# A change to a kernel

A Trainium2 kernel in Tile for eight cores. Each change is traced through the code before it is run; then its result is given, and at the end why.

## The inputs

From the reference program:

~~~python
kernel_name = 'mk_conv_attn_hybrid_d2_conv_nchw128_f0d9c6'
~~~

The reference program's inputs, by name, type and shape, before any split over the cores:

~~~text
x: bfloat16 [4, 128, 64, 64]
L0_conv_Wq: bfloat16 [64, 128]
L0_conv_sq: bfloat16 [64]
L0_conv_bq: bfloat16 [64]
L0_conv_Wk: bfloat16 [64, 128]
L0_conv_sk: bfloat16 [64]
L0_conv_bk: bfloat16 [64]
L0_conv_Wvg: bfloat16 [256, 128]
L0_conv_svg: bfloat16 [256]
L0_conv_bvg: bfloat16 [256]
L0_conv_Wp: bfloat16 [128, 128]
L0_conv_sp: bfloat16 [128]
L0_conv_bp: bfloat16 [128]
L1_attn_W: bfloat16 [128, 128]
L1_attn_b: bfloat16 [128]
L1_ffn_W: bfloat16 [128, 128]
L1_ffn_V: bfloat16 [128, 128]
L1_ffn_gamma: bfloat16 [128]
L1_ffn_beta: bfloat16 [128]
~~~

## The kernel

This version passes the check below. Parts that the changes do not touch are left out, as marked.

~~~python
import contextlib
import ml_dtypes
import numpy as np
import concourse.bass as bass
import concourse.tile as tile
from concourse import mybir
from concourse.libnrt import (
    PhysicalAddress,
    get_dma_mask_from_physical,
    logical_to_physical_core_id,
)
F32 = mybir.dt.float32
BF = mybir.dt.bfloat16
AF = mybir.ActivationFunctionType
ALU = mybir.AluOpType
GROUPS = [list(range(8))]
P = 128
NARMS = 512
SHIFT_B = 64.0
WARM = 6
LCH = 4
SUM_LO = 1e-30
SUM_HI = 1e30
VV_MAX = 1.25
def input_shard_spec():
    return {}
def _target(arm, rank, limit=16):
    lg = arm.logical - arm.logical % 8 + rank
    phys = logical_to_physical_core_id(lg, arm.node_id_4, trn_type="TRN2")
    mask = get_dma_mask_from_physical(arm.pa.phys, phys)
    engines = [e for e in range(16) if mask >> e & 1][:limit]
    assert len(engines) == limit
    pa = PhysicalAddress.from_phys(phys, node_id=arm.node_id_4)
    return pa.pnc, pa.rid, sum(1 << e for e in engines)
def fallback(tc, x, out, *, wqT, wkT, wvgT, wpT, w1, w2, vT, rowt, qk4, ones_bf, mhalf, consts, ident_bf, identg, gam, bet):
    nc = tc.nc
    v, a, pe, gp = nc.vector, nc.scalar, nc.tensor, nc.gpsimd
    X = mybir.AxisListType.X
    ident = consts[:, 0:128]
    with contextlib.ExitStack() as st:
# ... lines 41 to 44 left out
        t2T = big.tile([P, 4, 4096], F32, name="f_t2T")
        x2T = big.tile([P, 4, 4096], BF, name="f_x2T")
        bst = big.tile([P, 128, 6], F32, name="f_bst")
        w2T = big.tile([P, P], BF, name="f_w2T")
        def psum(dt=F32):
            return pss.tile([P, 512 if dt == F32 else 1024], dt, name="fs", tag="fs")
        def rsqrt(dst, var, eps):
            v.tensor_scalar(out=dst, in0=var, scalar1=eps, scalar2=None, op0=ALU.add)
            gp.tensor_tensor(out=dst, in0=dst, in1=mhalf[:, 0:1], op=ALU.pow)
        def layer_norm(src, dst):
            s6 = wk_.tile([P, 6], F32, name="fs6")
            mv = wk_.tile([P, 2], F32, name="fmv")
            rs = wk_.tile([P, 1], F32, name="frs")
            v.bn_stats(out=s6[:], in_=src)
            v.bn_aggr(out=mv[:], in_=s6[:])
            rsqrt(rs[:], mv[:, 1:2], 1e-5)
            v.tensor_scalar(out=dst, in0=src, scalar1=mv[:, 0:1], scalar2=rs[:], op0=ALU.subtract, op1=ALU.mult)
        def transposed(src, dst):
            t = psum(BF)
            pe.transpose(out=t[:, 0:128], in_=src, identity=ident_bf[:])
            v.tensor_copy(out=dst, in_=t[:, 0:128])
        def attend(q, keys, vals):
            m8 = wk_.tile([P, 8], F32, name="fm8")
            for c in range(8):
                s = psum()
                pe.matmul(s[:], lhsT=q, rhs=keys[:, c * 512 : (c + 1) * 512], start=True, stop=True)
                v.tensor_reduce(out=m8[:, c : c + 1], in_=s[:], axis=X, op=ALU.max)
            nm = wk_.tile([P, 1], F32, name="fnm")
            v.tensor_reduce(out=nm[:], in_=m8[:], axis=X, op=ALU.max)
            v.tensor_scalar(out=nm[:], in0=nm[:], scalar1=-1.0, scalar2=None, op0=ALU.mult)
            o = pso.tile([P, 512], F32, name="fo", tag="fo")
            for c in range(8):
                s = psum()
                pe.matmul(s[:], lhsT=q, rhs=keys[:, c * 512 : (c + 1) * 512], start=True, stop=True)
                p = wk_.tile([P, 512], BF, name="fp")
# ... lines 80 to 83 left out
                pT = wk_.tile([P, 512], BF, name="fpT")
                v.tensor_copy(out=pT[:], in_=t[:, 0:512])
                for k in range(4):
                    pe.matmul(
                        o[:, 0:129], lhsT=pT[:, k * 128 : (k + 1) * 128], rhs=vals[:, c * 4 + k, 0:129],
                        start=(c == 0 and k == 0), stop=(c == 7 and k == 3),
                    )
            oc = wk_.tile([P, 129], F32, name="foc")
            v.tensor_copy(out=oc[:], in_=o[:, 0:129])
            r = wk_.tile([P, 1], F32, name="fr")
# ... lines 94 to 96 left out
        with tc.sbuf_pool(name="fbat", bufs=1) as bat:
            xk = bat.tile([P, 4096], BF, name="f_x")
            xn = bat.tile([P, 4096], BF, name="f_xn")
            q2T = xn
            qf = bat.tile([P, 4096], BF, name="f_q")
            kf = bat.tile([P, 4096], BF, name="f_k")
            va = bat.tile([P, 32, 132], BF, name="f_v")
            ga = bat.tile([P, 32, P], BF, name="f_g")
            t1 = bat.tile([P, 32, P], F32, name="f_t1")
            xl = bat.tile([P, 32, 132], BF, name="f_xl")
            gst = bat.tile([P, 8, 6], F32, name="f_gst")
            gm = bat.tile([P, 8], F32, name="f_gm")
            v.memset(va[:], 1.0)
            v.memset(xl[:], 1.0)
            with tc.For_i(0, 4, 1) as b:
# ... lines 112 to 133 left out
                for t in range(32):
# ... lines 135 to 138 left out
                    tmp = wk_.tile([P, P], BF, name="ftmp")
                    a.activation(tmp[:], s[:, 128:256], AF.Tanh, scale=0.5)
                    v.tensor_scalar(out=ga[:, t, :], in0=tmp[:], scalar1=0.25, scalar2=0.25, op0=ALU.mult, op1=ALU.add)
                with tc.For_i(0, 32, 1) as qt:
                    oc, r = attend(qf[0:64, bass.ds(qt * 128, 128)], kf[0:64, :], va)
                    tm = wk_.tile([P, P], BF, name="ftm")
                    v.tensor_scalar(out=tm[:], in0=oc[:, 0:128], scalar1=r[:, 0:1], scalar2=1.0, op0=ALU.mult, op1=ALU.add)
                    v.tensor_tensor(out=tm[:], in0=tm[:], in1=ga[:, bass.ds(qt, 1), :].rearrange("p t c -> p (t c)"), op=ALU.mult)
                    gT = wk_.tile([P, P], BF, name="fgT")
# ... lines 148 to 152 left out
                    tt = wk_.tile([P, P], F32, name="ftt")
                    v.tensor_copy(out=tt[:], in_=y[:, 0:128])
                    v.tensor_copy(out=t1[:, bass.ds(qt, 1), :].rearrange("p t c -> p (t c)"), in_=tt[:])
                    xx = wk_.tile([P, P], BF, name="fxx")
                    layer_norm(tt[:], xx[:])
                    v.tensor_copy(out=xl[:, bass.ds(qt, 1), 0:128].rearrange("p t c -> p (t c)"), in_=xx[:])
                    xT = wk_.tile([P, P], BF, name="fxT")
# ... lines 160 to 163 left out
                with tc.For_i(0, 32, 1) as qt:
                    oc, r = attend(q2T[:, bass.ds(qt * 128, 128)], q2T, xl)
                    t2 = wk_.tile([P, P], F32, name="ft2")
                    v.scalar_tensor_tensor(
                        out=t2[:], in0=oc[:, 0:128], scalar=r[:, 0:1],
                        in1=t1[:, bass.ds(qt, 1), :].rearrange("p t c -> p (t c)"), op0=ALU.mult, op1=ALU.add,
                    )
                    xx = wk_.tile([P, P], BF, name="fxx2")
                    layer_norm(t2[:], xx[:])
                    xT = wk_.tile([P, P], BF, name="fxT2")
                    transposed(xx[:], xT[:])
                    flat = b * 4096 + qt * 128
                    v.tensor_copy(out=x2T[:].rearrange("p b t -> p (b t)")[:, bass.ds(flat, 128)], in_=xT[:])
                    w = psum()
                    pe.matmul(w[:, 0:128], lhsT=w2T[:], rhs=xT[:], start=True, stop=True)
# ... lines 179 to 182 left out
        with tc.sbuf_pool(name="fscan", bufs=1) as sc:
            ys = sc.tile([P, 4097, 4], BF, name="f_ys")
            bn = sc.tile([P, 6], F32, name="f_bn")
            dg = sc.tile([P, P], BF, name="f_dg")
            w2aT = sc.tile([P, P], BF, name="f_w2aT")
# ... lines 188 to 196 left out
            with tc.For_i(0, 4096, 64) as t0:
                wx = wk_.tile([P, 4, 64], BF, name="fwx")
                v.tensor_copy(out=wx[:], in_=x2T[:, :, bass.ds(t0, 64)])
                y = wk_.tile([P, 65, 4], BF, name="fy")
                v.tensor_copy(out=y[:, 0, :], in_=ys[:, bass.ds(t0, 1), :].rearrange("p t b -> p (t b)"))
                for j in range(64):
                    s = psum()
                    pe.matmul(s[:, 0:4], lhsT=w2aT[:], rhs=wx[:, :, j], start=True, stop=False)
                    pe.matmul(s[:, 0:4], lhsT=vT[:], rhs=y[:, j, :], start=False, stop=True)
                    a.activation(y[:, j + 1, :], s[:, 0:4], AF.Sigmoid, bias=bn[:, 4:5])
                v.tensor_copy(out=ys[:, bass.ds(t0 + 1, 64), :], in_=y[:, 1:65, :])
            for b in range(4):
                for c in range(0, 4096, 1024):
                    ob = wk_.tile([P, 1024], BF, name="fob")
                    v.tensor_tensor(out=ob[:], in0=t2T[:, b, c : c + 1024], in1=ys[:, 1 + c : 1025 + c, b], op=ALU.add)
                    nc.sync.dma_start(out=out[b, :, :, :].rearrange("c h w -> c (h w)")[:, c : c + 1024], in_=ob[:])
def kernel(tc, ins, outs):
    nc = tc.nc
# ... lines 215 to 227 left out
    seldram = nc.inline_tensor(np.tile(sel_np.reshape(1, 72), (P, 1)), name="sel_tab")
    outer = contextlib.ExitStack()
    ctx = contextlib.ExitStack()
    with outer, ctx:
# ... lines 232 to 236 left out
        ps_s = ctx.enter_context(tc.psum_pool(name="ps_s", bufs=3))
        ps_o = ctx.enter_context(tc.psum_pool(name="ps_o", bufs=1))
        pid = nc.partition_id()
        batch = pid // 2
        half = pid % 2
        xk = cst.tile([P, 4096], BF, name="xk")
        consts = keep.tile([P, 384], F32, name="consts")
        mhalf0 = cst.tile([P, 1], F32, name="mhalf0")
        v.memset(mhalf0[:], -0.5)
        ident = consts[:, 0:128]
        for i, (piece, eng) in enumerate(((0, nc.sync), (2, nc.scalar), (1, nc.sync), (3, nc.scalar))):
            h0 = half * 32 if piece < 2 else 32 - half * 32
            eng.dma_start(
                out=xk[:, piece * 1024 : (piece + 1) * 1024].rearrange("c (h w) -> c h w", w=64),
                in_=x[bass.ds(batch, 1), :, bass.ds(h0 + (piece % 2) * 16, 16), :].rearrange("b c h w -> c (b h) w"),
            )
        def load(name, src, shape, eng):
            t = (keep if name in ("w1", "w2", "gam", "bet") else cst).tile(shape, BF, name="in_" + name)
            eng.dma_start(out=t[:], in_=src)
            return t
        col = lambda ap: ap.rearrange("(p one) -> p one", one=1)
        row = lambda ap: ap.rearrange("(one p) -> one p", one=1)
        warm = cst.tile([P, 1], F32, name="warm")
        a.activation(warm[:], mhalf0[:], AF.Exp)
        ident_bf = keep.tile([P, P], BF, name="ident_bf")
        rowt = keep.tile([1, 1024], BF, name="rowt")
        def load_row(name, c0, eng):
            n = ins[name].shape[0]
            eng.dma_start(out=rowt[0:1, c0 : c0 + n], in_=row(ins[name]))
# ... lines 266 to 282 left out
        selt = cst.tile([P, 9], F32, name="selt")
        nc.sync.dma_start(out=selt[:], in_=seldram[:, bass.ds(pid * 9, 9)])
        odd = selt[:, 8:9]
        VS = 132
        KVW = 512 + 4 * VS
        ones_bf = keep.tile([P, P], BF, name="ones_bf")
        ones32 = cst.tile([P, P], F32, name="ones32")
        gp.memset(ones32[:], 1.0)
        mhalf = keep.tile([P, 4], F32, name="mhalf")
        wkT = keep.tile([P, 2, P], BF, name="wkT")
        va = cst.tile([P, 32, VS], BF, name="va")
        kv_own = [cst.tile([P, KVW], BF, name=f"kvown{g}") for g in range(4)]
        kv_oth = [cst.tile([P, KVW], BF, name=f"kvoth{g}") for g in range(4)]
        bshift = cst.tile([P, 1], F32, name="bshift")
# ... lines 297 to 301 left out
        for g in range(4):
            gp.memset(kv_own[g][:, 512:].rearrange("p (t c) -> p t c", c=VS)[:, :, 128:VS], 1.0)
        def psum(name, dt=F32):
            return ps_s.tile([P, 1024 if dt == F32 else 2048], dt, name=name, tag="s")
        gst = cst.tile([P, 5, 6], F32, name="gst")
        gacc = cst.tile([P, 4], F32, name="gacc")
        junk = cst.tile([P, 1024], BF, name="junk")
# ... lines 309 to 314 left out
        gmv = cst.tile([P, 2], F32, name="gmv")
# ... lines 316 to 321 left out
        gm = cst.tile([P, 4], F32, name="gm")
# ... lines 323 to 326 left out
        xn = [cst.tile([P, 512], BF, name=f"xn{i}") for i in range(8)]
        def xnorm(i, eng=v):
            eng.tensor_scalar(
                out=xn[i][:], in0=xk[:, i * 512 : (i + 1) * 512],
                scalar1=gm[:, 0:1], scalar2=gm[:, 3:4], op0=ALU.subtract, op1=ALU.mult,
            )
        def xn_tile(t):
            return xn[t // 4][:, (t % 4) * 128 : (t % 4 + 1) * 128]
        qk4 = keep.tile([P, 4], F32, name="qk4")
        bbc = cst.tile([P, 768], F32, name="bbc")
        wqT = keep.tile([P, P], BF, name="wqT")
        wvgT = keep.tile([P, 256], BF, name="wvgT")
        wpT = keep.tile([P, P], BF, name="wpT")
        w2p = keep.tile([P, P], BF, name="w2p")
        w2T = cst.tile([P, P], BF, name="w2T")
        vT = keep.tile([P, P], BF, name="vT")
# ... lines 343 to 350 left out
        for k in range(2):
            c1 = min(1024, 256 + 512 * (k + 1))
            pe.matmul(pb[:, 512 * k : 512 * k + c1 - 256 - 512 * k], lhsT=ones_bf[0:1, :], rhs=rowt[0:1, 256 + 512 * k : c1], start=True, stop=True)
        a.copy(bbc[:], pb[:, 0:768])
# ... lines 355 to 358 left out
        v.tensor_copy(out=qk4[:], in_=pc[:, 0:4])
        v.tensor_scalar(out=qk4[:, 0:3:2], in0=qk4[:, 0:3:2], scalar1=0.125, scalar2=None, op0=ALU.mult)
        v.tensor_tensor(out=wvgT[:], in0=pw[:, 128:384], in1=bbc[:, 256:512], op=ALU.mult)
        qd = [cst.tile([P, 512], BF, name=f"qd{g}") for g in range(4)]
        kp = [cst.tile([P, 512], BF, name=f"kp{i}") for i in range(4)]
        ga = cst.tile([P, 16, P], BF, name="ga")
        def qproj(g):
            t = psum(f"pq{g}")
            pe.matmul(t[:, 0:512], lhsT=wqT[:], rhs=xn[g][:], start=True, stop=True)
            if g == 0:
                a.activation(qd[g][:], t[:, 0:512], AF.Identity, bias=qk4[:, 0:1], scale=qk4[:, 2:3])
                return
            v.tensor_scalar(out=qd[g][:], in0=t[:, 0:512], scalar1=qk4[:, 2:3], scalar2=qk4[:, 0:1], op0=ALU.mult, op1=ALU.add)
        def kproj(i):
            t = psum(f"pk{i}")
            pe.matmul(t[:, 0:512], lhsT=wkT[:, 0, :], rhs=xn[i][:], start=True, stop=False)
            pe.matmul(t[:, 0:512], lhsT=wkT[:, 1, :], rhs=xn[4 + i][:], start=False, stop=True)
            v.tensor_scalar(out=kp[i][:], in0=t[:, 0:512], scalar1=qk4[:, 3:4], scalar2=qk4[:, 1:2], op0=ALU.mult, op1=ALU.add)
        def proj8(name, tiles, w0, pe_bias=False):
            t = psum(name)
            if pe_bias:
                for k in range(2):
                    pe.matmul(
                        t[:, 512 * k : 512 * k + 512].rearrange("p (t c) -> p t c", c=128), lhsT=ones_bf[0:1, :],
                        rhs=rowt[0:1, 256 + w0 : 256 + w0 + 128].unsqueeze(1).to_broadcast([1, 4, 128]), start=True, stop=False, skip_group_check=True,
                    )
            for n, tt in enumerate(tiles):
                pe.matmul(t[:, n * 128 : (n + 1) * 128], lhsT=xn_tile(tt), rhs=wvgT[:, w0 : w0 + 128], start=(n % 4 == 0 and not pe_bias), stop=True, skip_group_check=True)
            if pe_bias:
                return t[:].rearrange("p (t c) -> p t c", c=128)
            h = wr2.tile([P, 8, P], F32, name="hvg")
            v.tensor_tensor(
                out=h[:], in0=t[:].rearrange("p (t c) -> p t c", c=128),
                in1=bbc[:, w0 : w0 + 128].unsqueeze(1).to_broadcast([P, 8, 128]), op=ALU.add,
            )
            return h[:]
        va4 = va[:].rearrange("p (z t) c -> p z t c", z=2)
        def vproj(i):
            h = proj8(f"pv{i}", [4 * i + n for n in range(4)] + [16 + 4 * i + n for n in range(4)], 0, i == 0)
            a.activation(va4[:, :, 4 * i : 4 * i + 4, 0:128], h.rearrange("p (z t) c -> p z t c", z=2), AF.Tanh, scale=0.5)
        def gproj(i):
            h = proj8(f"pg{i}", [8 * i + n for n in range(8)], 128)
            tmp = wr2.tile([P, 8, P], BF, name="gtmp")
            a.activation(tmp[:], h, AF.Tanh, scale=0.5)
            v.tensor_scalar(out=ga[:, 8 * i : 8 * i + 8, :], in0=tmp[:], scalar1=0.25, scalar2=0.25, op0=ALU.mult, op1=ALU.add)
        def wp_weights():
            t = psum("pw3", BF)
            pe.transpose(out=t[:, 0:128], in_=wp[:], identity=ident_bf[:])
            v.tensor_tensor(out=wpT[:], in0=t[:, 0:128], in1=bbc[:, 640:768], op=ALU.mult)
        def late_weights():
            v.tensor_scalar(out=w2p[:], in0=w2[:], scalar1=w2[:, 127:128], scalar2=None, op0=ALU.subtract)
            t = psum("pw4", BF)
            pe.transpose(out=t[:, 128:256], in_=w2p[:], identity=ident_bf[:])
            pe.transpose(out=t[:, 256:384], in_=vv[:], identity=ident_bf[:])
            v.tensor_copy(out=w2T[:], in_=t[:, 128:256])
            v.tensor_copy(out=vT[:], in_=t[:, 256:384])
            t = psum("pvv")
            pe.matmul(t[:, 0:128], lhsT=vv[:], rhs=vv[:], start=True, stop=True)
            v.tensor_reduce(out=vflag[:], in_=t[:, 0:128], axis=mybir.AxisListType.X, op=ALU.add, apply_absolute_value=True)
            v.tensor_scalar(out=vflag[:], in0=vflag[:], scalar1=VV_MAX, scalar2=None, op0=ALU.is_gt)
            v.tensor_scalar(out=identg[:], in0=ident, scalar1=gam[:, 0:1], scalar2=None, op0=ALU.mult)
        bcol = cst.tile([P, P], BF, name="bcol")
        gp.memset(bcol[:], 0.0)
        identg = keep.tile([P, P], F32, name="identg")
        sums = cst.tile([P, 32], F32, name="sums")
        vflag = cst.tile([P, 1], F32, name="vflag")
        flag_mine = cst.tile([P, 2], F32, name="flag_mine")
        flag_all = cst.tile([P, 8, 2], F32, name="flag_all")
        SW = 9 + WARM // 2
        stat_mine = cst.tile([P, SW], F32, name="stat_mine")
        gp.memset(stat_mine[:], 0.0)
        stat_all = cst.tile([P, 8, SW], F32, name="stat_all")
        outg = [cst.tile([P, 8, 512], BF, name=f"outg{g}") for g in range(4)]
        t1 = cst.tile([P, 16, P], F32, name="t1")
        t2T = cst.tile([P, 2048], F32, name="t2T")
        x2T = cst.tile([P, 8 + 2048], BF, name="x2T")
        gp.memset(x2T[:], 1.0)
        bst = cst.tile([P, 6, 6], F32, name="bst")
        shared = [t[:] for t in kv_oth] + [stat_all[:], flag_all[:]] + [t[:] for t in outg]
        cc = ctx.enter_context(tc.collective(replica_groups=GROUPS, shared_outs=shared, sems=11))
        def rsqrt_ln(src4, st, mv, rs, eps):
            n = len(src4)
            for s in range(n):
                v.bn_stats(out=st[:, s, :], in_=src4[s])
            for s in range(n):
                v.bn_aggr(out=mv[:, s, :], in_=st[:, s, :])
            v.tensor_scalar(out=rs[:, 0:n], in0=mv[:, 0:n, 1], scalar1=eps, scalar2=None, op0=ALU.add)
            gp.tensor_tensor(out=rs[:, 0:n], in0=rs[:, 0:n], in1=mhalf[:, 0:n], op=ALU.pow)
        def layer_norm(src4, eps, dst4):
            st = wrk.tile([P, 4, 6], F32, name="lnst")
            mv = wrk.tile([P, 4, 2], F32, name="lnmv")
            rs = wrk.tile([P, 4], F32, name="lnrs")
            rsqrt_ln(src4, st, mv, rs, eps)
            for s in range(len(src4)):
                v.tensor_scalar(out=dst4[s], in0=src4[s], scalar1=mv[:, s, 0:1], scalar2=rs[:, s : s + 1], op0=ALU.subtract, op1=ALU.mult)
        def epi_a(g, o):
            oc = wrk.tile([P, 4, VS], F32, name="oc")
            for h in range(2):
                v.tensor_copy(out=oc[:, 2 * h : 2 * h + 2, 0:129], in_=o[h][:, 0 : 2 * VS].rearrange("p (t c) -> p t c", c=VS)[:, :, 0:129])
            gp.tensor_copy(out=sums[:, 4 * g : 4 * g + 4], in_=oc[:, :, 128])
            rs = wrk.tile([P, 4], F32, name="rsa")
            gt = wrk.tile([P, 4, P], BF, name="gated")
            tm = wrk.tile([P, 4, P], BF, name="tma")
            v.reciprocal(out=rs[:], in_=oc[:, :, 128])
            for s in range(4):
                v.tensor_scalar(out=tm[:, s, :], in0=oc[:, s, 0:128], scalar1=rs[:, s : s + 1], scalar2=1.0, op0=ALU.mult, op1=ALU.add)
            v.tensor_tensor(out=gt[:], in0=tm[:], in1=ga[:, g * 4 : g * 4 + 4, :], op=ALU.mult)
            yield
            yield
            tp = psum(f"tpa{g}", BF)
            for s in range(4):
                pe.transpose(out=tp[:, s * 128 : (s + 1) * 128], in_=gt[:, s, :], identity=ident_bf[:])
            gT = wrk.tile([P, 512], BF, name="gT")
            v.tensor_copy(out=gT[:], in_=tp[:, 0:512])
            yield
            y = psum(f"ya{g}")
            for s in range(4):
                tt = g * 4 + s
                os_ = y[:, s * 128 : (s + 1) * 128]
                pe.matmul(os_, lhsT=xk[:, tt * 128 : (tt + 1) * 128], rhs=ident_bf[:], start=(s == 0), stop=False, skip_group_check=True)
                pe.matmul(os_, lhsT=gT[:, s * 128 : (s + 1) * 128], rhs=wpT[:], start=False, stop=True, skip_group_check=True)
            v.tensor_tensor(
                out=t1[:, g * 4 : g * 4 + 4, :], in0=y[:, 0:512].rearrange("p (t c) -> p t c", c=128),
                in1=bbc[:, 512:640].unsqueeze(1).to_broadcast([P, 4, 128]), op=ALU.add,
            )
            kv = kv_own[g]
            vv_ = kv[:, 512:].rearrange("p (t c) -> p t c", c=VS)
            layer_norm([t1[:, g * 4 + s, :] for s in range(4)], 1e-5, [vv_[:, s, 0:128] for s in range(4)])
            yield
            yield
            yield
            tp = psum(f"tpb{g}", BF)
            for s in range(4):
                pe.transpose(out=tp[:, s * 128 : (s + 1) * 128], in_=vv_[:, s, 0:128], identity=ident_bf[:])
            xT = wrk.tile([P, 512], BF, name="xT")
            v.tensor_copy(out=xT[:], in_=tp[:, 0:512])
            yield
            q = psum(f"qb{g}")
            pe.matmul(q[:, 0:512], lhsT=w1[:], rhs=xT[:], start=True, stop=True)
            v.tensor_copy(out=kv[:, 0:512], in_=q[:, 0:512])
            for arm in tc.SwitchCoreId([mybir.EngineType.Pool], n=NARMS):
                pnc, rid, mask = _target(arm, (arm.logical % 8) ^ 1)
                cc.remote_dma(kv_oth[g][:], kv[:], remote_sem=cc.sems[g], pid=pnc, routing_id=rid, dma_engine_mask=mask)
            cc.wait_inc(cc.sems[g], 16, acquire=[kv_oth[g][:]])
            yield
        def epi_b(g, o, subs, slot):
            n = len(subs)
            s0 = g * 4 + subs[0]
            c0 = s0 * 128
            rs = wrk.tile([P, 4], F32, name="rsb")
            t2 = wrk.tile([P, 4, P], F32, name="t2")
            if n == 1:
                ov, den = o[0][:, 0:128].unsqueeze(1), o[0][:, 128:129]
                v.tensor_copy(out=sums[:, 16 + s0 : 17 + s0], in_=den)
            else:
                oc = wrk.tile([P, 4, VS], F32, name="oc")
                m = n // len(o)
                for h in range(len(o)):
                    v.tensor_copy(out=oc[:, m * h : m * h + m, 0:129], in_=o[h][:, 0 : m * VS].rearrange("p (t c) -> p t c", c=VS)[:, :, 0:129])
                ov, den = oc[:, :, 0:128], oc[:, 0:n, 128]
                gp.tensor_copy(out=sums[:, 16 + s0 : 16 + s0 + n], in_=den)
            v.reciprocal(out=rs[:, 0:n], in_=den)
            for s in range(n):
                v.scalar_tensor_tensor(out=t2[:, s, :], in0=ov[:, s, :], scalar=rs[:, s : s + 1], in1=t1[:, s0 + s, :], op0=ALU.mult, op1=ALU.add)
            x2 = wrk.tile([P, 4, P], BF, name="x2")
            st = wrk.tile([P, 4, 6], F32, name="lnst")
            mv = wrk.tile([P, 4, 2], F32, name="lnmv")
            rl = wrk.tile([P, 4], F32, name="lnrs")
            rsqrt_ln([t2[:, s, :] for s in range(n)], st, mv, rl, 1e-5)
            def transpose_t2():
                tq = psum(f"tpd{s0}")
                for s in range(n):
                    pe.transpose(out=tq[:, s * 128 : (s + 1) * 128], in_=t2[:, s, :], identity=ident)
                v.tensor_copy(out=t2T[:, c0 : c0 + n * 128], in_=tq[:, 0 : n * 128])
            if n > 1:
                transpose_t2()
            for s in range(n):
                v.tensor_scalar(out=x2[:, s, :], in0=t2[:, s, :], scalar1=mv[:, s, 0:1], scalar2=rl[:, s : s + 1], op0=ALU.subtract, op1=ALU.mult)
            yield
            yield
            tp = psum(f"tpc{s0}", BF)
            for s in range(n):
                pe.transpose(out=tp[:, s * 128 : (s + 1) * 128], in_=x2[:, s, :], identity=ident_bf[:])
            v.tensor_copy(out=x2T[0:127, WARM + c0 : WARM + c0 + n * 128], in_=tp[0:127, 0 : n * 128])
            yield
            wx = psum(f"wx{s0}")
            pe.matmul(wx[:, 0 : n * 128], lhsT=w2T[:], rhs=x2T[:, WARM + c0 : WARM + c0 + n * 128], start=True, stop=True)
            v.bn_stats(out=bst[:, slot, :] if slot < 6 else stat_mine[:, 3:9], in_=wx[:, 0 : n * 128])
            yield
            if n == 1:
                transpose_t2()
            yield
        pend = []
        def advance(n=1):
            for _ in range(n):
                for it in list(pend):
                    try:
                        next(it)
                    except StopIteration:
                        pend.remove(it)
        def front_a(g, j):
            s = psum(f"sa{g}_{j}")
            for k in range(2):
                r = slice(64 * k, 64 * k + 64)
                pe.matmul(s[:, k * 512 : (k + 1) * 512], lhsT=kp[j // 4][r, (j % 4) * 128 : (j % 4 + 1) * 128], rhs=qd[g][r, :], start=True, stop=True)
            p = ptp.tile([P, 1024], BF, name="pa", tag="p")
            a.activation(p[:], s[:], AF.Exp)
            return p
        def kv_tile(i):
            src = (kv_own, kv_oth)[i // 4 % 2][i // 8]
            s = i % 4
            return src[:, s * 128 : (s + 1) * 128], src[:, 512 + s * VS : 512 + s * VS + 129]
        def front_b(g, j):
            s = psum(f"sb{g}_{j}")
            for k in range(2):
                pe.matmul(s[:, k * 512 : (k + 1) * 512], lhsT=kv_tile(2 * j + k)[0], rhs=kv_own[g][:, 0:512], start=True, stop=True)
            p = ptp.tile([P, 1024], BF, name="pb", tag="p")
            a.activation(p[:], s[:], AF.Exp, bias=bshift[:, 0:1])
            return p
        def new_o(nm):
            return [ps_o.tile([P, 512], F32, name=f"o{h}{nm}", tag=f"o{h}") for h in range(2)]
        def av(o, p, vt, first, last):
            for s in range(4):
                pe.matmul(
                    o[s // 2][:, (s % 2) * VS : (s % 2) * VS + 129], lhsT=p[:, s * 128 : (s + 1) * 128], rhs=vt,
                    start=(first and s % 2 == 0), stop=last, skip_group_check=True,
                )
        def keep_warm(n, rhs, tag, lhsT=ones_bf):
            t = ps_o.tile([P, 512], F32, name="idle" + tag, tag="o0")
            for _ in range(n):
                pe.matmul(t[:, 0 : rhs.free_size()], lhsT=lhsT[:], rhs=rhs, start=True, stop=True)
        probs = {}
        xnorm(0, v)
        xnorm(4, v)
        qproj(0)
        kproj(0)
        fronts_a = [(g, j) for g in range(4) for j in range(16)]
        nfa = 0
        def run_a(upto):
            nonlocal nfa
            while nfa < min(upto, 64):
                probs[("a",) + fronts_a[nfa]] = front_a(*fronts_a[nfa])
                nfa += 1
        with tc.manual_schedule(engines={mybir.EngineType.PE}):
            run_a(2)
            xnorm(1)
            xnorm(5)
            xnorm(3, gp)
            xnorm(7, gp)
            xnorm(2)
            xnorm(6)
            vproj(0)
            kproj(1)
            run_a(4)
            hooks = {
                (0, 0): [lambda: kproj(2)],
                (0, 1): [lambda: vproj(1)],
                (0, 2): [lambda: kproj(3)],
                (0, 3): [lambda: vproj(2)],
                (0, 4): [lambda: qproj(1)],
                (0, 5): [lambda: vproj(3)],
                (0, 7): [lambda: gproj(0)],
                (1, 0): [wp_weights],
                (1, 4): [lambda: qproj(2)],
                (1, 6): [lambda: gproj(1)],
                (2, 4): [lambda: qproj(3)],
                (3, 2): [late_weights],
            }
            for g in range(4):
                o = new_o(f"a{g}")
                for b in range(8):
                    run_a(16 * g + 2 * b + 6)
                    for h in hooks.get((g, b), ()):
                        h()
                    for j in (2 * b, 2 * b + 1):
                        p = probs.pop(("a", g, j))
                        for k in range(2):
                            av(o, p[:, k * 512 : (k + 1) * 512], va[:, 16 * k + j, 0:129], j == 0 and k == 0, j == 15 and k == 1)
                    if g < 3 or b < 7:
                        advance()
                pend.append(epi_a(g, o))
        LEAD = 17
        fronts = [(g, j) for g in range(4) for j in range(16)]
        nf = 0
        def run_fronts(upto):
            nonlocal nf
            while nf < min(upto, len(fronts)):
                probs[("b",) + fronts[nf]] = front_b(*fronts[nf])
                nf += 1
        run_fronts(2)
        for g in range(3):
            o = new_o(f"b{g}")
            for j in range(16):
                n = g * 16 + j
                lead = 2 + min(n * 15 // 44, LEAD - 2)
                run_fronts(n + 1 + lead)
                p = probs.pop(("b", g, j))
                for k in range(2):
                    av(o, p[:, k * 512 : (k + 1) * 512], kv_tile(2 * j + k)[1], j == 0 and k == 0, j == 15 and k == 1)
                advance(2 if g == 0 else (j % 2))
            pend.append(epi_b(g, o, [0, 1, 2, 3], g))
        run_fronts(64)
        for s in range(4):
            o = ps_o.tile([P, 512], F32, name=f"ol{s}", tag=f"o{s % 2}")
            for i in range(32):
                p = probs["b", 3, i // 2]
                pe.matmul(
                    o[:, 0:129], lhsT=p[:, (i % 2) * 512 + s * 128 : (i % 2) * 512 + (s + 1) * 128], rhs=kv_tile(i)[1],
                    start=(i == 0), stop=(i == 31),
                )
                if i % 8 == 7:
                    advance()
            pend.append(epi_b(3, [o], [s], 3 + s))
        keep_warm(20, kv_own[0][:, 0:128], "t0")
        while pend:
            advance()
        keep_warm(24, x2T[:, WARM + 1920 : WARM + 2048], "t1")
        bmv = cst.tile([P, 2], F32, name="bmv")
        v.bn_aggr(out=bmv[:], in_=bst[:].rearrange("p a b -> p (a b)"))
        v.memset(stat_mine[:, 0:1], 1920.0)
        v.tensor_copy(out=stat_mine[:, 1:2], in_=bmv[:, 0:1])
        v.tensor_scalar(out=stat_mine[:, 2:3], in0=bmv[:, 1:2], scalar1=1920.0, scalar2=None, op0=ALU.mult)
        v.tensor_copy(out=stat_mine[0:127, 9:SW].bitcast(BF), in_=x2T[0:127, 2048 : 2048 + WARM])
        cc.remote_dma_broadcast_einops(stat_all[:], stat_mine[:], remote_sem=cc.sems[4], repeat="R p f -> S p R f")
        cc.wait_inc(cc.sems[4], 16, acquire=[stat_all[:]])
        bsum = cst.tile([P, 8], F32, name="bsum")
        w2aT = cst.tile([P, P], BF, name="w2aT")
        dg = cst.tile([P, P], BF, name="dg")
        v.bn_aggr(out=bsum[:, 0:2], in_=stat_all[:, :, 0:9])
        v.tensor_scalar(out=bsum[:, 2:3], in0=bsum[:, 1:2], scalar1=1e-5, scalar2=None, op0=ALU.add)
        gp.tensor_tensor(out=bsum[:, 3:4], in0=bsum[:, 2:3], in1=mhalf[:, 0:1], op=ALU.pow)
        v.tensor_scalar(out=dg[:], in0=identg[:], scalar1=bsum[:, 3:4], scalar2=None, op0=ALU.mult)
        pwa = psum("pwa")
        pe.matmul(pwa[:, 0:128], lhsT=w2p[:], rhs=dg[:], start=True, stop=False)
        v.tensor_scalar(out=bsum[:, 4:5], in0=gam[:], scalar1=bsum[:, 3:4], scalar2=-1.0, op0=ALU.mult, op1=ALU.mult)
        v.scalar_tensor_tensor(out=bcol[:, 127:128], in0=bsum[:, 0:1], scalar=bsum[:, 4:5], in1=bet[:], op0=ALU.mult, op1=ALU.add)
        pe.matmul(pwa[:, 0:128], lhsT=bcol[:], rhs=ident_bf[:], start=False, stop=True)
        v.tensor_copy(out=w2aT[:], in_=pwa[:, 0:128])
        hx = cst.tile([P, WARM, 8], F32, name="hx")
        v.tensor_tensor(
            out=hx[:], in0=stat_all[:, :, 9:SW].bitcast(BF).rearrange("p r f -> p f r"),
            in1=selt[:, 0:8].unsqueeze(1).to_broadcast([P, WARM, 8]), op=ALU.mult,
        )
        with nc.allow_low_precision("one summand is nonzero"):
            v.tensor_reduce(out=x2T[0:127, 0:WARM], in_=hx[0:127, :, :], axis=mybir.AxisListType.X, op=ALU.add)
        fl = cst.tile([P, 32], F32, name="fl")
        v.tensor_scalar(out=fl[:], in0=sums[:], scalar1=SUM_LO, scalar2=SUM_HI, op0=ALU.max, op1=ALU.min)
        v.tensor_tensor(out=fl[:], in0=fl[:], in1=sums[:], op=ALU.not_equal)
        v.tensor_reduce(out=flag_mine[:, 0:1], in_=fl[:], axis=mybir.AxisListType.X, op=ALU.max)
        v.tensor_copy(out=flag_mine[:, 1:2], in_=vflag[:])
        cc.remote_dma_broadcast_einops(flag_all[:], flag_mine[:], remote_sem=cc.sems[10], repeat="R p f -> S p R f")
        cc.wait_inc(cc.sems[10], 16, acquire=[flag_all[:]])
        NB = 512 // LCH
        y = []
        for blk in range(4):
            t = wrk.tile([P, NB], BF, name=f"y{blk}", tag=f"y{blk}")
            gp.memset(t[:], 0.5)
            y.append(t)
        x2v = x2T[:].rearrange("p (t l) -> p t l", l=LCH)
        rbig = [psum(f"rn{i}") for i in range(3)]
        rlast = new_o("rn")
        rslots = [[t[:, h * 512 : h * 512 + NB] for h in range(2)] for t in rbig] + [[t[:, 0:NB] for t in rlast]]
        def step(blk, st):
            s = rslots[blk][st % 2]
            c0 = blk * NB + st // LCH
            pe.matmul(s, lhsT=w2aT[:], rhs=x2v[:, c0 : c0 + NB, st % LCH], start=True, stop=False)
            pe.matmul(s, lhsT=vT[:], rhs=y[blk][:], start=False, stop=True)
            yn = wrk.tile([P, NB], BF, name=f"y{blk}", tag=f"y{blk}")
            a.activation(yn[:], s, AF.Sigmoid)
            if blk == 0 and st < WARM and (WARM - 1 - st) % LCH == 0:
                cf = (WARM - 1 - st) // LCH
                v.tensor_scalar(out=yn[:, cf : cf + 1], in0=yn[:, cf : cf + 1], scalar1=odd[:, 0:1], scalar2=None, op0=ALU.mult)
            y[blk] = yn
            if st >= WARM:
                j = st - WARM
                tview = t2T[:, blk * 512 : (blk + 1) * 512].rearrange("p (t l) -> p t l", l=LCH)[:, :, j]
                oview = outg[blk][:, 0, :].rearrange("p (t l) -> p t l", l=LCH)[:, :, j]
                (gp if blk == 3 else v).tensor_tensor(out=oview, in0=tview, in1=yn[:], op=ALU.add)
        pieces = [(0, 0, 256), (0, 256, 256), (1, 0, 512), (2, 0, 512), (3, 0, 512)]
        def finish():
            engs = [mybir.EngineType.Pool, mybir.EngineType.SP, mybir.EngineType.Activation]
            qs = (nc.sync, nc.scalar)
            rows = out.rearrange("b c (z h) w -> b c z (h w)", z=2)
            for arm in tc.SwitchCoreId(engs, n=NARMS):
                r = arm.logical % 8
                if r == 0:
                    for blk in range(4):
                        qs[blk % 2].dma_start(out=rows[0, :, 0, 512 * blk : 512 * blk + 512], in_=outg[blk][:, 0, :])
                    for i, (blk, c0, n) in enumerate(pieces):
                        cc.wait_inc(cc.sems[5 + i], 56, acquire=[outg[blk][:, 1:8, c0 : c0 + n]])
                        t0 = 512 * blk + c0
                        qs[i % 2].dma_start(out=rows[0, :, 1, t0 : t0 + n], in_=outg[blk][:, 1, c0 : c0 + n])
                        for b in range(1, 4):
                            qs[(b + i) % 2].dma_start(out=rows[b, :, :, t0 : t0 + n], in_=outg[blk][:, 2 * b : 2 * b + 2, c0 : c0 + n])
                else:
                    for i, (blk, c0, n) in enumerate(pieces):
                        pnc, rid, mask = _target(arm, 0, 8)
                        cc.remote_dma(outg[blk][:, r, c0 : c0 + n], outg[blk][:, 0, c0 : c0 + n], remote_sem=cc.sems[5 + i], pid=pnc, routing_id=rid, dma_engine_mask=mask)
        E = mybir.EngineType
        with tc.manual_schedule(engines={E.PE, E.Activation, E.DVE, E.Pool, E.SP}):
            for st in range(WARM + LCH):
                for blk in range(4):
                    step(blk, st)
            finish()
            fsum = cst.tile([P, 1], F32, name="fsum")
            fint = cst.tile([P, 1], mybir.dt.int32, name="fint")
            v.tensor_reduce(out=fsum[:], in_=flag_all[:].rearrange("p r f -> p (r f)"), axis=mybir.AxisListType.X, op=ALU.add)
            pf = psum("pf")
            pe.matmul(pf[:, 0:1], lhsT=ones32[:], rhs=fsum[:], start=True, stop=True)
            v.tensor_copy(out=fint[:], in_=pf[:, 0:1])
            unsafe = nc.values_load(fint[0:1, 0:1], min_val=0, max_val=4096)
        ctx.close()
# ... lines 771 to 776 left out
~~~

## The check

Each version is built for the chip and then run in the instruction-level simulator with its race detector on. The run must end, and the outputs must be finite and agree with the reference within bounds. A version can fail by a data race, a semaphore race, a deadlock, NaN or inf, wrong values, a read of memory that it has not written, or a refusal by the build. The simulator fills memory that was never written with NaN and refuses most reads of bytes that still belong to an earlier tile. Tile gives a tile its slot at its first write; tiles of one tag take their slots in the order in which the code first writes them, while other ready work may be reordered; a deadlock over slots is found when the kernel is built.

## Change 1, to the kernel above

~~~diff
--- before.py
+++ after.py
@@ -451,6 +451,9 @@
             rsqrt_ln(src4, st, mv, rs, eps)
             for s in range(len(src4)):
                 v.tensor_scalar(out=dst4[s], in0=src4[s], scalar1=mv[:, s, 0:1], scalar2=rs[:, s : s + 1], op0=ALU.subtract, op1=ALU.mult)
+        def wait(steps):
+            for _ in range(steps):
+                yield
         def epi_a(g, o):
             oc = wrk.tile([P, 4, VS], F32, name="oc")
             for h in range(2):
@@ -463,14 +466,13 @@
             for s in range(4):
                 v.tensor_scalar(out=tm[:, s, :], in0=oc[:, s, 0:128], scalar1=rs[:, s : s + 1], scalar2=1.0, op0=ALU.mult, op1=ALU.add)
             v.tensor_tensor(out=gt[:], in0=tm[:], in1=ga[:, g * 4 : g * 4 + 4, :], op=ALU.mult)
-            yield
-            yield
+            yield from wait(3)
             tp = psum(f"tpa{g}", BF)
             for s in range(4):
                 pe.transpose(out=tp[:, s * 128 : (s + 1) * 128], in_=gt[:, s, :], identity=ident_bf[:])
             gT = wrk.tile([P, 512], BF, name="gT")
             v.tensor_copy(out=gT[:], in_=tp[:, 0:512])
-            yield
+            yield from wait(1)
             y = psum(f"ya{g}")
             for s in range(4):
                 tt = g * 4 + s
@@ -484,15 +486,13 @@
             kv = kv_own[g]
             vv_ = kv[:, 512:].rearrange("p (t c) -> p t c", c=VS)
             layer_norm([t1[:, g * 4 + s, :] for s in range(4)], 1e-5, [vv_[:, s, 0:128] for s in range(4)])
-            yield
-            yield
-            yield
+            yield from wait(5)
             tp = psum(f"tpb{g}", BF)
             for s in range(4):
                 pe.transpose(out=tp[:, s * 128 : (s + 1) * 128], in_=vv_[:, s, 0:128], identity=ident_bf[:])
             xT = wrk.tile([P, 512], BF, name="xT")
             v.tensor_copy(out=xT[:], in_=tp[:, 0:512])
-            yield
+            yield from wait(1)
             q = psum(f"qb{g}")
             pe.matmul(q[:, 0:512], lhsT=w1[:], rhs=xT[:], start=True, stop=True)
             v.tensor_copy(out=kv[:, 0:512], in_=q[:, 0:512])
@@ -500,7 +500,6 @@
                 pnc, rid, mask = _target(arm, (arm.logical % 8) ^ 1)
                 cc.remote_dma(kv_oth[g][:], kv[:], remote_sem=cc.sems[g], pid=pnc, routing_id=rid, dma_engine_mask=mask)
             cc.wait_inc(cc.sems[g], 16, acquire=[kv_oth[g][:]])
-            yield
         def epi_b(g, o, subs, slot):
             n = len(subs)
             s0 = g * 4 + subs[0]
@@ -531,23 +530,21 @@
                     pe.transpose(out=tq[:, s * 128 : (s + 1) * 128], in_=t2[:, s, :], identity=ident)
                 v.tensor_copy(out=t2T[:, c0 : c0 + n * 128], in_=tq[:, 0 : n * 128])
             if n > 1:
+                yield from wait(4)
                 transpose_t2()
             for s in range(n):
                 v.tensor_scalar(out=x2[:, s, :], in0=t2[:, s, :], scalar1=mv[:, s, 0:1], scalar2=rl[:, s : s + 1], op0=ALU.subtract, op1=ALU.mult)
-            yield
-            yield
+            yield from wait(4)
             tp = psum(f"tpc{s0}", BF)
             for s in range(n):
                 pe.transpose(out=tp[:, s * 128 : (s + 1) * 128], in_=x2[:, s, :], identity=ident_bf[:])
             v.tensor_copy(out=x2T[0:127, WARM + c0 : WARM + c0 + n * 128], in_=tp[0:127, 0 : n * 128])
-            yield
+            yield from wait(1)
             wx = psum(f"wx{s0}")
             pe.matmul(wx[:, 0 : n * 128], lhsT=w2T[:], rhs=x2T[:, WARM + c0 : WARM + c0 + n * 128], start=True, stop=True)
             v.bn_stats(out=bst[:, slot, :] if slot < 6 else stat_mine[:, 3:9], in_=wx[:, 0 : n * 128])
-            yield
             if n == 1:
                 transpose_t2()
-            yield
         pend = []
         def advance(n=1):
             for _ in range(n):
@@ -634,45 +631,57 @@
                         p = probs.pop(("a", g, j))
                         for k in range(2):
                             av(o, p[:, k * 512 : (k + 1) * 512], va[:, 16 * k + j, 0:129], j == 0 and k == 0, j == 15 and k == 1)
-                    if g < 3 or b < 7:
                         advance()
                 pend.append(epi_a(g, o))
-        LEAD = 17
-        fronts = [(g, j) for g in range(4) for j in range(16)]
-        nf = 0
-        def run_fronts(upto):
-            nonlocal nf
-            while nf < min(upto, len(fronts)):
-                probs[("b",) + fronts[nf]] = front_b(*fronts[nf])
-                nf += 1
-        run_fronts(2)
-        for g in range(3):
-            o = new_o(f"b{g}")
-            for j in range(16):
-                n = g * 16 + j
-                lead = 2 + min(n * 15 // 44, LEAD - 2)
-                run_fronts(n + 1 + lead)
-                p = probs.pop(("b", g, j))
-                for k in range(2):
-                    av(o, p[:, k * 512 : (k + 1) * 512], kv_tile(2 * j + k)[1], j == 0 and k == 0, j == 15 and k == 1)
-                advance(2 if g == 0 else (j % 2))
-            pend.append(epi_b(g, o, [0, 1, 2, 3], g))
-        run_fronts(64)
-        for s in range(4):
-            o = ps_o.tile([P, 512], F32, name=f"ol{s}", tag=f"o{s % 2}")
-            for i in range(32):
-                p = probs["b", 3, i // 2]
-                pe.matmul(
-                    o[:, 0:129], lhsT=p[:, (i % 2) * 512 + s * 128 : (i % 2) * 512 + (s + 1) * 128], rhs=kv_tile(i)[1],
-                    start=(i == 0), stop=(i == 31),
-                )
-                if i % 8 == 7:
+                advance()
+            LEAD = 17
+            fronts = [(g, j) for g in range(4) for j in range(16)]
+            nf = 0
+            def run_fronts(upto):
+                nonlocal nf
+                while nf < min(upto, len(fronts)):
+                    probs[("b",) + fronts[nf]] = front_b(*fronts[nf])
+                    nf += 1
+            run_fronts(2)
+            for g in range(3):
+                o = new_o(f"b{g}")
+                for j in range(16):
+                    n = g * 16 + j
+                    run_fronts(n + 3 + min(n * 15 // 44, LEAD - 2))
+                    p = probs.pop(("b", g, j))
+                    for k in range(2):
+                        av(o, p[:, k * 512 : (k + 1) * 512], kv_tile(2 * j + k)[1], j == 0 and k == 0, j == 15 and k == 1)
                     advance()
-            pend.append(epi_b(3, [o], [s], 3 + s))
-        keep_warm(20, kv_own[0][:, 0:128], "t0")
-        while pend:
-            advance()
-        keep_warm(24, x2T[:, WARM + 1920 : WARM + 2048], "t1")
+                pend.append(epi_b(g, o, [0, 1, 2, 3], g))
+                advance()
+            run_fronts(64)
+            oa = psum("ol03")
+            ob = new_o("l")
+            ol = [oa[:, 0:512], ob[0][:], ob[1][:], oa[:, 512:1024]]
+            def last(s, i0, i1):
+                for i in range(i0, i1):
+                    p = probs["b", 3, i // 2]
+                    pe.matmul(
+                        ol[s][:, 0:129], lhsT=p[:, (i % 2) * 512 + s * 128 : (i % 2) * 512 + (s + 1) * 128], rhs=kv_tile(i)[1],
+                        start=(i == 0), stop=(i == 31),
+                    )
+                    if i % 8 == 7:
+                        advance()
+                if i1 == 32:
+                    pend.append(epi_b(3, [ol[s]], [s], 3 + s))
+                    advance()
+            last(0, 0, 24)
+            last(1, 0, 24)
+            last(0, 24, 32)
+            last(1, 24, 32)
+            last(2, 0, 32)
+            last(3, 0, 32)
+            while len(pend) > 1:
+                advance()
+            keep_warm(36, kv_own[0][:, 0:128], "t0")
+            while pend:
+                advance()
+            keep_warm(48, x2T[:, WARM + 1920 : WARM + 2048], "t1")
         bmv = cst.tile([P, 2], F32, name="bmv")
         v.bn_aggr(out=bmv[:], in_=bst[:].rearrange("p a b -> p (a b)"))
         v.memset(stat_mine[:, 0:1], 1920.0)
~~~

### Trace

1. Hunks in order.
 - `wait(steps)`: a generator yielding `steps` times.
 - `epi_a`: pauses go from 2, 1, 3, 1 and a trailing 1 to 3, 1, 5, 1 and none. Affected are the "s" tiles `tpa`, `ya`, `tpb`, `qb`, then `kv_own[g]`, `kv_oth[g]` and `cc.sems[g]`.
 - `epi_b`: `wait(4)` before `transpose_t2` when n > 1, `wait(4)` before `tpc`, `wait(1)` before `wx`, and no trailing pauses.
 - Phase a: the `if g < 3 or b < 7` goes, so `advance()` sits in the `for j` body; one `advance()` follows each append.
 - Phase b moves inside `manual_schedule` for PE. Its `advance(2 if g == 0 else (j % 2))` becomes one `advance()` per j, and there is one more after each append.
 - The tail uses `oa` (an "s" slot, two banks) and `ob` (tags "o0", "o1"), split by `last`; the `keep_warm` counts grow.

2. Names. `wait` is read only through `yield from wait(...)`. `ol[s]` is an access pattern; `epi_b` slices `o[0][:, 0:128]` and `o[0][:, 128:129]`, and slicing a pattern is legal. `lead` has no remaining reader. `nonlocal nf` still binds in `kernel`. Closed.

3. Front count. `run_fronts(n + 1 + lead)` with `lead = 2 + min(n * 15 // 44, LEAD - 2)` equals the new `n + 3 + min(n * 15 // 44, LEAD - 2)`. The number of `p` tiles held is therefore unchanged at each j.

4. Call counts of `epi_a`, calling `next` number 1 the first.
 - Call 1 runs `oc` through `gt` and stops at the first of three yields; calls 2 and 3 only yield.
 - Call 4 runs `tpa` and `gT`.
 - Call 5 runs `ya`, `t1` and `layer_norm`, then stops at the first of five yields; calls 6 to 9 only yield.
 - Call 10 runs `tpb` and `xT`.
 - Call 11 runs `qb`, `v.tensor_copy(out=kv[:, 0:512], in_=q[:, 0:512])`, the `remote_dma` and `cc.wait_inc(cc.sems[g], 16, ...)`.

5. First trips, g = 0 to 2. Each `epi_a(g)` gets call 1 after its append, and the next group's 8 x 2 trips give 16 more. Call 11 falls at the tenth j of the next group, so `kv_own[0..2]` and `kv_oth[0..2]` are written and acquired in program order before phase b. `wp_weights` at hook (1, 0) precedes `epi_a(0)` call 5, which reads `wpT`. These groups close.

6. Last trip, g = 3. Is `kv_own[3]` written before a `front_b` reads it? After phase a, `epi_a(3)` has had exactly call 1. Phase b then gives one call after each j, so before the fronts of trip j it has had 1 + j calls.

7. Fronts issued in trip j of group 0, total j + 3 + j*15//44:
 - j = 0: 3. j = 3: 3 + 3 + 1 = 7. j = 6: 6 + 3 + 2 = 11.
 - j = 7: 7 + 3 + 2 = 12, so indices 0 to 11 are issued.
 - j = 8: 8 + 3 + 2 = 13, so `front_b(0, 12)` is issued here.
 - j = 9: 9 + 3 + 3 = 15, so `front_b(0, 13)` and `front_b(0, 14)`.

 At j = 8, `epi_a(3)` has had 9 calls. Calls 10 and 11 come after the avs of j = 8 and j = 9.

8. What `front_b(0, 12)` reads. `kv_tile(24)`: 24 // 4 % 2 = 0, so `kv_own`; 24 // 8 = 3, so `kv_own[3]`; s = 0, so columns 0:128. `kv_tile(25)` gives columns 128:256. The two matmuls' `lhsT` are thus together `kv_own[3][:, 0:256]`. The printed writers of `kv_own[3]` are the memset of `[:, 512:]` columns 128:VS, the `layer_norm` into `[:, 512:]` columns 0:128 (call 5, done), and the copy into `[:, 0:512]` (call 11, not yet traced). Lines 297 to 301 are left out; no printed line fills columns 0:512 earlier.

9. Could a dependency repair this? Tile derives orders from the access history as the code is traced. A read traced before the write is ordered ahead of it as a write-after-read, not behind it. PE is also in manual order, with `front_b(0, 12)` ahead of the call-10 transposes and the call-11 `qb` matmul. The read thus sees bytes nobody has written, on every schedule.

10. Was the old order different? The old `epi_a(3)` pauses put its copy at call 8, and `advance(2)` per j reached call 8 after j = 3, where 7 fronts had been issued. The halved rate and the longer pauses together pass the point where index 12 is needed.

11. Same fault downstream. `front_b(0, 14)` at j = 9 reads `kv_tile(28)`: 28 // 4 % 2 = 1, giving `kv_oth[3]`. Its remote write and `wait_inc` on `cc.sems[3]` belong to call 11, after j = 9's fronts. That read is also ahead of the acquire, but it comes after index 12 on PE.

12. The tail's PSUM. `oa` keeps one of three "s" slots from `last(0, 0, 24)` until the reads of `ol[3]`. Do the others starve? The pool hands slots out as they are released, and two remain for `tpd`, `tpc` and `wx`, each read by a DVE copy or `bn_stats` soon after it is written. `ol[0]` and `ol[3]` are columns 0:512 and 512:1024, two 2 KiB banks, so the start of `ol[3]` clears no bits of `ol[0]`; the PSUM page of the Trainium skill limits a first matmul's clearing to its own bank. No cycle appears.

13. `ob` on the "o0" and "o1" slots. `epi_b(2)` call 1 runs right after its append and copies both `o` tiles to `oc` on DVE, needing no later PE work. `ob[0]`'s first matmul can then wait for those copies and proceed.

14. `epi_b` in the tail. `epi_b(3, ..., s = 0)` reaches its `wx` at call 6, within `last(2, 0, 32)`. At most about two single-tile epilogues overlap; the depth of `wrk` is in a part left out and is not judged here.

15. Weighing. No deadlock over slots shows at build. The certain fault is `front_b(0, 12)` reading `kv_own[3][:, 0:256]` before any write. The simulator holds NaN there, but the cause and first event is the read of unwritten memory. The later `kv_oth[3]` read is second. The forecast is a failure by a read of memory never written.

Verdict before the run: it reads memory that it has not written, or goes out of bounds (chance of passing: 4 in 100).

### Result

The version read memory that it had not written, or went out of bounds.

~~~text
concourse.bass_interp.WorkerFailure: Worker process crashed during simulation: 3 (exit code 1), 4 (exit code 1)
Worker 3 raised RuntimeError: Attempt to read data for sbuf tensor kvown3_173 (id: 30) accessed memory that's uninitialized
(The other workers' errors are in this exception's `raised`, and on stderr.)
~~~

## Trying a fix

Steps 6 to 9 found it: `kvown3_173`, reported by worker 3, is `kv_own[3]`, whose columns 0:256 `front_b(0, 12)` reads at j = 8, before call 11. Group 0 needs two calls per j. Step 11's `kv_oth[3]` read is cured by the same line.

~~~diff
--- before.py
+++ after.py
@@ -652,5 +652,5 @@
                     for k in range(2):
                         av(o, p[:, k * 512 : (k + 1) * 512], kv_tile(2 * j + k)[1], j == 0 and k == 0, j == 15 and k == 1)
-                    advance()
+                    advance(2 if g == 0 else 1)
                 pend.append(epi_b(g, o, [0, 1, 2, 3], g))
                 advance()
~~~

With one call before group 0 and two per j, call 11 comes after j = 4, when only fronts 0 to 7 are issued. Index 12 follows at j = 8 and index 14 at j = 9, after the copy and the acquire. Groups 1 and 2 keep one call per j. The remaining risk is a hidden fault in the tail: two single-tile epilogues overlap, and `oa` holds one "s" slot; neither shows a cycle. Chance of passing: 86 in 100.

The patched version passed the check.

The pass confirms that call 11, now after j = 4, precedes every read it must; the patched version was not run on a chip. It cures the fault. It gives up the single `advance()` per j in group 0. "Group 0 needs two calls per j" is too strong: ten calls by the end of j = 7 suffice. Two fewer pauses in `epi_a(3)` would also put the copy there, by count and not by a run.

## Why change 1 failed

Tile draws dependencies from the traced order, so a write reached through a generator must be traced before the first read of its bytes. Before the change the shorter pauses put the copy at call 8, and `advance(2 if g == 0 else (j % 2))` made that call after j = 3, with 7 fronts issued. By the code's order a chip would be harmed too (not run): its scores would use stale SBUF bytes.

The trace in hindsight. The forecast was right, and steps 6 to 9 decided it. Step 10 holds: the old pauses at the new rate would finish after j = 6, and the new pauses at the old rate after j = 5, so only the two together fail. Step 8 left open whether unprinted lines fill columns 0:512; the message settles that they do not fill all that was read. Step 11's second fault is absent from the patched version, where the acquire comes after j = 4 and index 14 still at j = 9. The failing run stopped in simulation before the tail of steps 12 to 14, but its build had already found no deadlock over slots there. Step 14 left the depth of `wrk` unjudged, and the pass of the patched version, which leaves that tail alone, supports these steps in the simulator.

To carry over. When a change alters both a generator's pauses and how often it is advanced, count the call that performs each write, for the last group as well as the early ones, against the loop trip whose run-ahead first issues a read of those bytes.
